# A change to a kernel

A Trainium2 kernel in raw Bass. Each change is traced through the code before it is run; then its result is given, and at the end why.

## The inputs

From the reference program:

~~~python
kernel_name = 'mk_vit_tower_d1_tok_img512_r4_66f744'
~~~

The reference program's inputs, by name, type and shape:

~~~text
x: float32 [64, 3, 112, 112]
L0_tok_W_patch: float32 [768, 128]
L0_tok_b_patch: float32 [128]
L0_tok_pos_embed: float32 [1, 49, 128]
L0_tok_W_coord: float32 [128, 8]
L0_tok_b_coord: float32 [8]
L0_tok_W_spinor: float32 [128, 4]
L0_tok_b_spinor: float32 [4]
L0_tok_W_embed: float32 [8, 128]
L0_tok_b_embed: float32 [128]
L0_tok_ln_gamma: float32 [128]
L0_tok_ln_beta: float32 [128]
L0_tok_W_out: float32 [128, 128]
L0_tok_b_out: float32 [128]
L0_attn_W: float32 [384, 128]
L0_attn_b: float32 [384]
L0_ffn_router_w: float32 [128, 4]
L0_ffn_router_b: float32 [4]
L0_ffn_enc_w1: float32 [4, 128, 256]
L0_ffn_enc_b1: float32 [4, 256]
L0_ffn_enc_w2: float32 [4, 256, 256]
L0_ffn_enc_b2: float32 [4, 256]
L0_ffn_enc_g: float32 [4, 256]
L0_ffn_enc_beta: float32 [4, 256]
L0_ffn_attn_in_w: float32 [4, 256, 768]
L0_ffn_attn_in_b: float32 [4, 768]
L0_ffn_attn_out_w: float32 [4, 256, 256]
L0_ffn_attn_out_b: float32 [4, 256]
L0_ffn_lstm_wi_f: float32 [4, 256, 1024]
L0_ffn_lstm_wh_f: float32 [4, 256, 1024]
L0_ffn_lstm_b_f: float32 [4, 1024]
L0_ffn_lstm_wi_b: float32 [4, 256, 1024]
L0_ffn_lstm_wh_b: float32 [4, 256, 1024]
L0_ffn_lstm_b_b: float32 [4, 1024]
L0_ffn_sig_w1: float32 [4, 512, 256]
L0_ffn_sig_b1: float32 [4, 256]
L0_ffn_sig_w2: float32 [4, 256, 256]
L0_ffn_sig_b2: float32 [4, 256]
L0_ffn_tan_w1: float32 [4, 512, 256]
L0_ffn_tan_b1: float32 [4, 256]
L0_ffn_tan_w2: float32 [4, 256, 256]
L0_ffn_tan_b2: float32 [4, 256]
L0_ffn_dec_w1: float32 [4, 256, 256]
L0_ffn_dec_b1: float32 [4, 256]
L0_ffn_dec_w2: float32 [4, 256, 128]
L0_ffn_dec_b2: float32 [4, 128]
L0_ffn_dec_g: float32 [4, 128]
L0_ffn_dec_beta: float32 [4, 128]
~~~

## The kernel

This version passes the check below. Parts that the changes do not touch are left out, as marked.

~~~python
from contextlib import ExitStack
import numpy as np
import concourse.bass as bass
from concourse import mybir
ALU = mybir.AluOpType
ACT = mybir.ActivationFunctionType
AX = mybir.AxisListType
F32 = mybir.dt.float32
BF16 = mybir.dt.bfloat16
P = 128
NB = 64
T = 49
N = NB * T
BC = 8
CH = BC * T
NCH = N // CH
# ... lines 17 to 22 stand in the diff
DF = 256
NH = 16
DH = DF // NH
TP = 64
# ... lines 27 to 31 left out
ENC_COLS = [("w1", 256), ("w2", 512), ("aiw", 1536), ("aow", 512), ("b1", 2), ("b2", 2), ("g", 2),
            ("beta", 2), ("bq", 2), ("bk", 2), ("bv", 2), ("bo", 2)]
DEC_COLS = [("sw1", 1024), ("tw1", 1024), ("sw2", 512), ("tw2", 512), ("dw1", 512), ("dw2", 256),
# ... lines 35 to 40 left out
    return sum(w for _, w in cols)
# ... lines 42 to 47 left out
class Steps:
    def __init__(self, sem, names):
        self.sem, self.names = sem, names.split()
        self.count = len(self.names)
    def before(self, it, shift=0):
        return it * self.count + (shift * self.count + 1)
    def after(self, it, name, shift=0):
        return it * self.count + (shift * self.count + self.names.index(name) + 2)
TOK_STEPS = ("embed addpos coord coordb sq2 proj man mul add mean center square var sqrt recip norm affine "
             "out store")
GRU_STEPS = ("mean center square var sqrt recip norm pre prebias preh hbias relu abs exp ln soft diff gates "
# ... lines 59 to 72 stand in the diff
        def sb(name, shape, dt=F32):
            return ctx.enter_context(nc.sbuf_tensor(name, shape, dt))
        def sem(name):
            return ctx.enter_context(nc.semaphore(name))
        memory = sb("memory", [P, 4 * N])
        hidden = sb("hidden", [P, 2 * N + 16])
        mixed = sb("mixed", [P, 2 * N])
# ... lines 80 to 83 left out
        lstm_sb = sb("lstm_sb", [P, LSTM_COLS])
        dec_sb = sb("dec_sb", [P, width(DEC_COLS)])
        const_sb = sb("const_sb", [P, width(CONST_COLS)])
        avg = sb("avg", [P, P])
        sel_sb = sb("sel_sb", [P, P])
# ... lines 89 to 97 stand in the diff
        enc = views(enc_sb, ENC_COLS)
        dec = views(dec_sb, DEC_COLS)
        tok = views(lstm_sb, TOK_COLS)
# ... lines 101 to 112 left out
        def bank(b, w=CH, rows=P):
            return ps[0:rows, b, 0:w]
        def two(b):
            return ps[:, b:b + 2, 0:CH]
        def tile(ap, m, w=CH):
            return ap[:, m * w:(m + 1) * w]
        def carve(base, start, *widths):
            got, at = [], start
            for w in widths:
                got.append(base[:, at:at + w])
                at += w
            return got, at
        def cols(i, s):
            return bass.ds(i * (STREAMS * CH) + s * CH, CH)
        patches_in, tokw_in, enc_in, lstm_in, lstmb_in, dec_in, saved = (
            sem(x) for x in ("patches_in", "tokw_in", "enc_in", "lstm_in", "lstmb_in", "dec_in", "saved"))
        clear, eps_set = sem("clear"), sem("eps_set")
        passed = sem("passed_pe"), sem("passed_pool")
        G = nc.gpsimd
# ... lines 132 to 134 left out
        en = [Steps(sem(f"enc_step{s}"), ENC_STEPS) for s in S4]
        ai = [Steps(sem(f"attin_step{s}"), IN_STEPS) for s in (0, 1)]
        ao = [Steps(sem(f"attout_step{s}"), OUT_STEPS) for s in (0, 1)]
        pr = [Steps(sem(f"pair_step{s}"), PAIR_STEPS) for s in (0, 1)]
        mk = [Steps(sem(f"mask_step{s}"), MASK_STEPS) for s in (0, 1)]
        su = [Steps(sem(f"sum_step{s}"), SUM_STEPS) for s in (0, 1)]
        de = [Steps(sem(f"dec_step{s}"), DEC_STEPS) for s in S4]
# ... lines 142 to 148 stand in the diff
        gates = sem("gates")
        v_cleared = sem("v_cleared")
        c_new, ig_new = sem("c_new"), sem("ig_new")
        c_tanh = sem("c_tanh")
        h_new = sem("h_new")
# ... lines 154 to 162 left out
        enc_space = [slots(memory, s * N, 2, 2, 1, 2) for s in S4]
        dec_space = [slots(base, start, 1, 1, 1, 2, 2)
                     for base, start in ((hidden, 0), (hidden, N), (mixed, 0), (mixed, N))]
        (km0, km1, prob0, prob1, pt0, pt1, rec0, rec1, hc0, hc1, vodd, mx0, mx1, ot0, ot1), att_end = carve(
            memory, 0, 1568, 1568, 1024, 1024, 784, 784, 196, 196, 2 * CH + 32, 2 * CH + 32, BC * 8 * 32, 16, 16, 2 * CH, 2 * CH)
        assert att_end <= 4 * N
        (qs0, qs1, ks0, ks1), _ = carve(dec_sb, 0, 2 * CH + 16, 2 * CH + 16, 2 * CH, 2 * CH)
# ... lines 170 to 172 left out
        rec = [rec0, rec1]
        mx = [mx0, mx1]
        vb = [v.rearrange("p (b h c) -> p b h c", b=BC, h=8) for v in (vbd[:, :], vodd)]
# ... lines 176 to 187 stand in the diff
            sp.dma_start(const_sb[:, :], consts).then_inc(tokw_in, 16)
            sp.dma_start(lstm_sb[:, 0:tw], tokw).then_inc(tokw_in, 16)
            sp.dma_start(wembed_sb, wembed).then_inc(tokw_in, 16)
            sp.dma_start(bcoord_sb, bcoord).then_inc(tokw_in, 16)
            sp.dma_start(bspin_sb, bspin).then_inc(tokw_in, 16)
            sp.dma_start(rb_sb, rbias.partition_broadcast(P)).then_inc(tokw_in, 16)
            sp.dma_start(mem4, patches[:, 0:4, :]).then_inc(patches_in, 16)
            sp.dma_start(mix2, patches[:, 4:6, :]).then_inc(patches_in, 16)
            with sp.Fori(0, E) as e:
                for c in (0, 1):
                    sp.wait_ge(ao[c].sem, ao[c].before(e * LOOPS))
                sp.dma_start(enc_sb[:, :], encw[e]).then_inc(enc_in, 16)
                for s in S4:
# ... lines 201 to 209 stand in the diff
                sp.wait_ge(de[s].sem, de[s].before(E * ITERS))
            sp.dma_start(out, acc[:, :]).then_inc(saved, 16)
            sp.wait_ge(saved, 16)
        @block.tensor
        def _(pe):
            def mm(o, l, r, start=True, stop=True, **kw):
                return pe.matmul(o, l, r, start=start, stop=stop, **kw)
            def average(st, it, need, s, m, x, k):
                pe.wait_ge(st[s].sem, st[s].after(it, need))
                for j in range(k):
                    last = mm(bank(2 * s + m), avg[:, :], tile(x, j), j == 0, j == k - 1)
                last.then_inc(st[s].sem, 1)
            def product(st, s, w, stride, rhs, k, ms=(0, 1)):
                for m in ms:
                    for j in range(k):
                        last = mm(bank(2 * s + m), w[:, j * stride + m * P:j * stride + (m + 1) * P], rhs(j),
                                  j == 0, j == k - 1)
# ... lines 227 to 233 stand in the diff
                    product(tk, s, tok["wp"], P, lambda j: mem4[:, j, cols(i, s)] if j < 4 else mix2[:, j - 4, cols(i, s)],
                            KP, (0,))
                for s in S4:
# ... lines 237 to 239 left out
                    mm(bank(2 * s, rows=4), tok["ws"], raw).then_inc(tk[s].sem, 1)
# ... lines 241 to 250 left out
                    pe.wait_ge(tk[s].sem, tk[s].after(i, "affine"))
# ... lines 252 to 261 left out
                    pe.wait_ge(gr[s].sem, gr[s].after(i, "norm"))
# ... lines 263 to 267 left out
            with pe.Fori(0, ITERS) as i:
# ... lines 269 to 273 left out
                for need, k in (("norm", 0), ("bias", 2)):
                    for s in S4:
                        pe.wait_ge(fi[s].sem, fi[s].after(i, need))
                        mm(bank(2 * s), wrep[:, k, :], xn[:, cols(i, s)])
                        mm(bank(2 * s + 1), wrep[:, k + 1, :], xn[:, cols(i, s)]).then_inc(fi[s].sem, 1)
            for s in S4:
                pe.wait_ge(fi[s].sem, fi[s].before(ITERS))
            with pe.Fori(0, E) as e:
                pe.wait_ge(enc_in, e * 16 + 16)
# ... lines 283 to 298 stand in the diff
                    for m in (0, 1):
                        for k in (0, 1):
                            at = k * 3 * DF + w0 + m * P
                            last = mm(bank(6 + m), enc["aiw"][:, at:at + P], hc[c][:, k, 0:CH], k == 0, k == 1)
                    last.then_inc(st.sem, 1)
                def project_q(c, it, shift):
                    pe.wait_ge(ai[c].sem, ai[c].after(it, "copy", shift))
                    project(c, 0, ai[c])
                def project_k(c, it, shift):
                    pe.wait_ge(ai[c].sem, ai[c].after(it, "qevac", shift))
                    project(c, DF, ai[c])
                def project_v(c, it, shift):
                    pe.wait_ge(ai[c].sem, ai[c].after(it, "kevac", shift))
                    for p in range(4):
                        for k in (0, 1):
                            for h in (0, 1):
                                b0 = (2 * p + h) * T
                                last = mm(ps[64 * h:64 * h + 64, 6 + p // 2, (p % 2) * DF:(p % 2 + 1) * DF],
# ... lines 317 to 324 stand in the diff
                                      tile(ot[c], k), k == 0, k == 1)
                    last.then_inc(ao[c].sem, 1)
                def scores(u, pit, shift):
                    c, p, st, b = u // 4 % 2, u % 4, pr[u % 2], 3 * (u % 2)
                    pe.wait_ge(mk[u % 2].sem, mk[u % 2].after(pit, "maskp", shift))
                    pe.wait_ge(st.sem, st.before(pit, shift))
                    for m in (0, 1):
                        for h in (0, 1):
                            b0 = m * CH + (2 * p + h) * T
                            last = mm(ps[64 * h:64 * h + 64, b + m, 0:CH], qs[c][:, b0:b0 + TP],
# ... lines 335 to 344 left out
                def weigh(u, pit, shift):
                    c, p, st, b = u // 4 % 2, u % 4, su[u % 2], 3 * (u % 2) + 2
                    pe.wait_ge(pr[u % 2].sem, pr[u % 2].after(pit, "turned", shift))
                    pe.wait_ge(st.sem, st.before(pit, shift))
                    for m in (0, 1):
                        for h in (0, 1):
                            for q in range(4):
                                at = m * 2 * T + h * T
                                mm(ps[32 * q:32 * q + 32, b, at:at + T], vb[c][:, 2 * p + h, 4 * m + q, :],
                                   probT[u % 2][:, 4 * m + q, h * T:(h + 1) * T])
                    for q in range(4):
                        last = mm(ps[32 * q:32 * q + 32, b, 4 * T:8 * T], const["onesbd"], probT[u % 2][:, q::4, :])
                    last.then_inc(st.sem, 1)
                def slot(i, u, first, final):
                    c, p = u // 4, u % 4
                    cit, pit = e * LOOPS + i, e * (2 * SLOTS) + i * (SLOTS // 2)
# ... lines 361 to 373 stand in the diff
                        project_k(*nxt)
# ... lines 375 to 385 stand in the diff
                project_q(0, e * LOOPS, 0)
                project_k(0, e * LOOPS, 0)
                project_v(0, e * LOOPS, 0)
                for u in range(SLOTS):
                    slot(0, u, True, False)
                with pe.Fori(1, LOOPS - 1) as i:
                    for u in range(SLOTS):
                        slot(i, u, False, False)
                for u in range(SLOTS):
# ... lines 395 to 409 stand in the diff
                                last = mm(ps[64 * d:64 * d + 64, 2 * par + half, :], xs4[:, par, k, 64 * d:64 * d + 64],
                                          wl[:, 2 * d, k, half * 512:half * 512 + 512], False, False,
                                          skip_group_check=True)
                            if half == 1 and k == 0 and between:
                                between()
                    last.then_inc(z_in, 1)
                def step(t, par, last_step=False):
                    pe.wait_ge(h_kept, e * (T + 1) + t + 1)
                    for half in (0, 1):
                        for k in (0, 1):
                            for d in (0, 1):
                                last = mm(ps[64 * d:64 * d + 64, 2 * par + half, :], hT2[:, k, 64 * d:64 * d + 64],
# ... lines 422 to 434 left out
                with pe.Fori(0, T // 2) as i:
                    step(i * 2, 0)
                    step(i * 2 + 1, 1)
                step(T - 1, 0, last_step=True)
# ... lines 439 to 448 stand in the diff
                        product(de, s, dec["tw1"], DF, lambda j: mem4[:, j, cols(i, s)], 4)
                    for need, w, src in (("trelu", "sw2", 3), ("sig", "tw2", 4), ("gate", "dw1", 3)):
                        for s in S4:
                            pe.wait_ge(de[s].sem, de[s].after(it, need))
                            product(de, s, dec[w], DF, lambda j: tile(dec_space[s][src], j), 2)
                    for s in S4:
# ... lines 455 to 463 stand in the diff
        @block.vector
        def _(dve):
            V = nc.vector
            def ts(o, i, a, b, op0, op1=None):
                return V.tensor_scalar(o, i, a, b, op0, op1) if op1 else V.tensor_scalar(o, i, a, None, op0)
            def center(st, it, s, x, src, need="mean", b=0):
                dve.wait_ge(st[s].sem, st[s].after(it, need))
                V.tensor_tensor(x, src, bank(2 * s + b), ALU.subtract).then_inc(st[s].sem, 1)
            def recip(st, it, s, rs):
                dve.wait_ge(st[s].sem, st[s].after(it, "sqrt"))
                V.reciprocal(rs, rs).then_inc(st[s].sem, 1)
            def norm(st, it, s, x, rs, k, o=None):
                dve.wait_ge(st[s].sem, st[s].after(it, "recip"))
# ... lines 477 to 490 stand in the diff
            dve.wait_ge(tokw_in, 96)
# ... lines 492 to 498 stand in the diff
                    dve.wait_ge(tk[s].sem, tk[s].after(i, "embed"))
                    V.tensor_tensor(raw.rearrange("p (b t) -> p b t", t=T),
                                    bank(2 * s).rearrange("p (b t) -> p b t", t=T),
                                    tok["pos"].unsqueeze(1).broadcast_to([P, BC, T]), ALU.add).then_inc(tk[s].sem, 1)
# ... lines 503 to 554 left out
            with dve.Fori(0, ITERS) as i:
# ... lines 556 to 587 left out
                for s in S4:
                    x, rs, lo, m1 = fin_space[s]
                    dve.wait_ge(fi[s].sem, fi[s].after(i, "recw"))
                    for k in range(E):
                        r = 32 * k
                        last = V.tensor_tensor(routed[r:r + 1, cols(i, s)], lo[r:r + 1, k * CH:(k + 1) * CH],
# ... lines 594 to 606 stand in the diff
                        norm(en, it, s, enc_space[s][0], enc_space[s][2], 2)
                for s in S4:
                    dve.wait_ge(en[s].sem, en[s].before(e * ITERS, ITERS))
                def q_evac(c, it, shift):
                    dve.wait_ge(ai[c].sem, ai[c].after(it, "q", shift))
                    for m in (0, 1):
                        last = ts(tile(qs[c], m), bank(6 + m), enc["bq"][:, m:m + 1], DH ** -0.5, ALU.add, ALU.mult)
# ... lines 614 to 628 stand in the diff
                        dve.wait_ge(pr[u % 2].sem, pr[u % 2].after(pit, "scores", shift - 1))
                    if p == 0:
                        dve.wait_ge(ai[c].sem, ai[c].after(cit, "kevac", cshift))
                    kk = ks[c][:, 2 * p * T:2 * (p + 1) * T].rearrange("p (b t) -> p b t", b=2)
                    V.tensor_tensor(masked[u % 2][:, 0, :, :, :], kk.unsqueeze(2).broadcast_to([P, 2, 8, T]),
                                    const["mask"].unsqueeze(1).unsqueeze(3).broadcast_to([P, 2, 8, T]),
                                    ALU.mult).then_inc(mk[u % 2].sem, 1)
                def finish_pair(u, pit, shift):
                    c, p, st, b = u // 4 % 2, u % 4, su[u % 2], 3 * (u % 2) + 2
                    dve.wait_ge(st.sem, st.after(pit, "pv", shift))
                    V.reciprocal(rec[u % 2], ps[:, b, 4 * T:8 * T]).then_inc(st.sem, 1)
                    dve.wait_ge(st.sem, st.after(pit, "recip", shift))
# ... lines 641 to 652 stand in the diff
                    has_next = not (final and c == 1)
                    sc = two(b).rearrange("p m (h t) -> p m h t", t=T)
                    mx3 = mx[u % 2].rearrange("p (m h) -> p m h", m=2)
                    if not (final and u == SLOTS - 1):
                        mask((u + 1) % SLOTS, cit, (u + 1) // SLOTS, pit, None if first and u == 0 else (u + 1) // 2)
                    dve.wait_ge(st.sem, st.after(pit, "scores", u // 2))
                    V.tensor_reduce(mx3, sc, AX.X, ALU.max).then_inc(st.sem, 1)
                    dve.wait_ge(st.sem, st.after(pit, "max", u // 2))
                    V.tensor_tensor(prob[u % 2][:, :, 0:T].rearrange("p (m h) t -> p m h t", m=2), sc,
# ... lines 662 to 673 stand in the diff
                q_evac(0, e * LOOPS, 0)
                mask(0, e * LOOPS, 0, None, None)
                dve.wait_ge(v_cleared, e + 1)
                v_evac(0, e * LOOPS, 0)
                for u in range(SLOTS):
                    slot(0, u, True, False)
                with dve.Fori(1, LOOPS - 1) as i:
                    for u in range(SLOTS):
                        slot(i, u, False, False)
# ... lines 683 to 707 stand in the diff
                    dve.wait_ge(gates, k * 3 + 1)
                    V.tensor_tensor(cell[:, :], cell[:, :], gate[:, DF:2 * DF], ALU.mult).then_inc(c_new, 1)
                    dve.wait_ge(gates, k * 3 + 2)
                    V.tensor_tensor(gate[:, 0:DF], gate[:, 0:DF], gate[:, 2 * DF:3 * DF], ALU.mult).then_inc(ig_new, 1)
                    dve.wait_ge(c_new, k * 2 + 1)
                    dve.wait_ge(ig_new, k + 1)
# ... lines 714 to 723 stand in the diff
                        x, sq, rs, a, b = dec_space[s]
# ... lines 725 to 735 stand in the diff
                        V.tensor_tensor(y, y, bank(2 * s + 1), ALU.mult).then_inc(de[s].sem, 1)
                    for s in S4:
                        y = dec_space[s][1]
                        dve.wait_ge(de[s].sem, de[s].after(it, "mulw"))
                        V.tensor_tensor(acc[:, cols(i, s)], acc[:, cols(i, s)], y, ALU.add).then_inc(de[s].sem, 1)
        @block.scalar
        def _(act):
            A = nc.scalar.activation
            ID = ACT.Identity
            def square(st, it, s, sq, x):
                act.wait_ge(st[s].sem, st[s].after(it, "center"))
                A(sq, x, ACT.Square).then_inc(st[s].sem, 1)
            def deviation(st, it, s, rs, m, scale=1.0):
                act.wait_ge(st[s].sem, st[s].after(it, "var"))
                A(rs, bank(2 * s + m), ACT.Sqrt, bias=eps[:, 0:1], scale=scale).then_inc(st[s].sem, 1)
            def evac(st, it, s, need, o, bias, func=ID):
                act.wait_ge(st[s].sem, st[s].after(it, need))
                for m in (0, 1):
                    last = A(tile(o, m), bank(2 * s + m), func, bias=bias[:, m:m + 1])
                last.then_inc(st[s].sem, 1)
# ... lines 756 to 770 left out
                    act.wait_ge(tk[s].sem, tk[s].after(i, "norm"))
# ... lines 772 to 774 left out
                    A(acc[:, cols(i, s)], bank(2 * s), ID, bias=tok["bo"]).then_inc(tk[s].sem, 1)
# ... lines 776 to 792 left out
                    act.wait_ge(gr[s].sem, gr[s].after(i, "relu"))
# ... lines 794 to 808 left out
            with act.Fori(0, ITERS) as i:
# ... lines 810 to 817 left out
                for s in S4:
                    lo = fin_space[s][2]
                    act.wait_ge(fi[s].sem, fi[s].after(i, "shift"))
                    A(lo, lo, ACT.Exp).then_inc(fi[s].sem, 1)
            with act.Fori(0, E) as e:
                with act.Fori(0, ITERS) as i:
                    it = e * ITERS + i
# ... lines 825 to 833 stand in the diff
                        act.wait_ge(en[s].sem, en[s].after(it, "norm"))
                        for m in (0, 1):
                            last = A(hid2[:, m, cols(i, s)], tile(enc_space[s][0], m), ID,
                                     bias=enc["beta"][:, m:m + 1], scale=enc["g"][:, m:m + 1])
                        last.then_inc(en[s].sem, 1)
                def k_evac(c, it, shift):
                    act.wait_ge(ai[c].sem, ai[c].after(it, "k", shift))
# ... lines 841 to 846 stand in the diff
                        last = A(mix2[:, m, bass.ds(chunk, CH)], bank(6 + m), ID, bias=enc["bo"][:, m:m + 1])
                    last.then_inc(ao[c].sem, 1)
                def slot(i, u, first, final):
                    c, p, st, b = u // 4, u % 4, pr[u % 2], 3 * (u % 2)
                    cit, pit = e * LOOPS + i, e * (2 * SLOTS) + i * (SLOTS // 2)
                    act.wait_ge(st.sem, st.after(pit, "shift", u // 2))
                    A(prob[u % 2][:, :, 0:T], prob[u % 2][:, :, 0:T], ACT.Exp).then_inc(st.sem, 1)
                    if p == 1 and not (first and c == 0):
# ... lines 855 to 865 stand in the diff
                    for u in range(SLOTS):
                        slot(i, u, False, False)
                for u in range(SLOTS):
                    slot(LOOPS - 1, u, False, True)
                store_out(1, e * LOOPS, LOOPS - 1, (NCH - 1) * CH)
                def lstm_step(t, par):
                    k = e * T + t
                    act.wait_ge(z_lo, k + 1)
                    A(gate[:, 0:2 * DF], ps[:, 2 * par, :], ACT.Sigmoid).then_inc(gates, 1)
                    act.wait_ge(z_hi, k + 1)
# ... lines 876 to 882 stand in the diff
                lstm_step(T - 1, 0)
                with act.Fori(0, ITERS) as i:
                    it = e * ITERS + i
                    for need, o, w, func in (("s1", 3, "sb1", ACT.Relu), ("t1", 4, "tb1", ACT.Relu),
                                             ("s2", 3, "sb2", ACT.Sigmoid), ("t2", 4, "tb2", ACT.Tanh),
                                             ("d1", 4, "db1", ACT.Relu)):
                        for s in S4:
# ... lines 890 to 900 stand in the diff
                          scale=dec["g"]).then_inc(de[s].sem, 1)
        @block.gpsimd
        def _(pool):
            G.memset(eps[:, :], EPS).then_inc(eps_set, 1)
            with pool.Fori(0, E) as e:
                def copy_chunk(c, it, shift, chunk):
                    pool.wait_ge(ai[c].sem, ai[c].before(it, shift))
                    held(pool)
                    for k in (0, 1):
                        last = G.tensor_copy(hc[c][:, k, :], hidden[:, bass.ds(chunk + k * N, CH + 16)])
# ... lines 911 to 952 left out
                with pool.Fori(0, T // 2 - 1) as i:
                    for par in (0, 1):
                        save(i * 2 + par)
                        pool.wait_ge(z_in, e * T + i * 2 + (par + 1))
                        held(pool)
                        turn(i * 2 + (par + 2), par)
                save(T - 3)
                pool.wait_ge(z_in, e * T + T - 2)
                held(pool)
# ... lines 962 to 968 stand in the diff
        if a.ndim == 2:
            a = a[:, :, None]
        e, r, w = a.shape
        parts.append(a.reshape(e, r // P, P, w).transpose(0, 2, 1, 3).reshape(e, P, -1))
    return np.ascontiguousarray(np.concatenate(parts, axis=2))
def kernel(**inputs):
# ... lines 975 to 988 left out
    consts = np.concatenate(
        [np.eye(P, dtype=f), np.kron(np.eye(8, dtype=f), np.ones((DH, 1), f)),
         np.kron(np.eye(2, dtype=f), np.ones((TP, DH), f))], axis=1)
    selw = np.zeros((E, P, P), f)
# ... lines 993 to 1003 stand in the diff
        "selw": selw, "encw": encw, "lstmw": lstmw, "lstmb": lstmb, "decw": decw,
    }
    arrays = {k: np.ascontiguousarray(v) for k, v in arrays.items()}
# ... lines 1007 to 1013 left out
~~~

## The check

Each version is built for the chip and then run in the instruction-level simulator with its race detector on. The run must end, and the outputs must be finite and agree with the reference within bounds. A version can fail by a data race, a semaphore race, a deadlock, NaN or inf, wrong values, a read of memory that it has not written, or a refusal by the build. The simulator fills memory that was never written with NaN and refuses most reads of bytes that still belong to an earlier tile.

## Change 1, to the kernel above

~~~diff
--- before.py
+++ after.py
@@ -17,6 +17,7 @@
 STREAMS = 4
 S4 = range(STREAMS)
 ITERS = NCH // STREAMS
+SPLIT_CHUNK = 4
 SLOTS = 8
 LOOPS = NCH // 2
 E = 4
@@ -59,14 +60,14 @@
              "gh ready")
 FIN_STEPS = ("mean center square var sqrt recip norm route bias route2 bias2 max1 max2 shift exp sum1 sum2 "
              "recw weight")
-ENC_STEPS = "w1 relu w2 bias mean center square var sqrt recip norm affine"
-IN_STEPS = "copy q qevac k kevac v vevac"
-OUT_STEPS = "addbv out store"
+ENC_STEPS = "w1 relu w2 bias square var sqrt recip norm affine"
+IN_STEPS = "copy q qevac k kevac v vfirst vlast"
+OUT_STEPS = "out store"
 MASK_STEPS = "maskv maskp"
 PAIR_STEPS = "scores max shift exp turn turned"
 SUM_STEPS = "pv recip norm"
-DEC_STEPS = ("s1 srelu t1 trelu s2 sig t2 tanh gate d1 drelu d2 bias mean center square var sqrt recip norm "
-             "affine route mulw add")
+DEC_STEPS = ("s1 srelu t1 trelu s2 sig t2 tanh gate d1 drelu d2 square var sqrt recip norm affine route "
+             "mulw add")
 def build(nc, patches, tokw, wembed, bcoord, bspin, rbias, consts, selw, encw, lstmw, lstmb, decw, out):
     ctx = ExitStack()
     with ctx:
@@ -89,9 +90,10 @@
         vbd = sb("vbd", [P, BC * 8 * 32])
         cell = sb("cell", [P, DF])
         hstep = sb("hstep", [P, DF])
-        tcell = sb("tcell", [P, DF])
         eps = sb("eps", [P, 1])
-        ones3 = sb("ones3", [P, TP], BF16)
+        ones_fb = sb("ones_fb", [P, 2, TP], BF16)
+        bias3 = sb("bias3", [P, 4 * DF], BF16)
+        rowsum = sb("rowsum", [P, 4])
         ps = ctx.enter_context(nc.psum_tensor("ps", [P, 8, 512], F32))
         const = views(const_sb, CONST_COLS)
         ident = const["ident"]
@@ -142,7 +144,12 @@
         scan = sem("scan")
         SCAN = 4
         bias_split = sem("bias_split")
-        SPLIT = 7
+        SPLIT = 6
+        bias_products = sem("bias_products")
+        enc_prep = sem("enc_prep")
+        dec_mean = sem("dec_mean")
+        dec_prep = sem("dec_prep")
+        PREP = 4
         x_turned = sem("x_turned")
         z_in = sem("z_in")
         z_lo, z_hi = sem("z_lo"), sem("z_hi")
@@ -176,12 +183,20 @@
         hc = [v.rearrange("p (k n) -> p k n", k=2) for v in (hc0, hc1)]
         qs, ks = (qs0, qs1), (ks0, ks1)
         ot = (ot0, ot1)
-        (b32, btmp, b3f, gate, xs, hT), _ = carve(hidden, 0, 2048, 1024, 1024, 1024, 512, 256)
+        (b32, btmp), _ = carve(mixed, SPLIT_CHUNK * CH, 4 * DF, 2 * DF)
         btmp = btmp.bitcast(BF16)
-        bias3 = b3f.bitcast(BF16)
+        (gate, xs, hT), _ = carve(hidden, 0, 4 * DF, 4 * P, DF)
         xs4 = xs.rearrange("p (r k c) -> p r k c", r=2, k=2)
         hT2 = hT.rearrange("p (k c) -> p k c", k=2)
         wl = lstm_sb[:, :].rearrange("p (w k n) -> p w k n", w=4, k=2)
+        def v_places(c, half, copy):
+            for h in (0, 1):
+                for o in (0, 1):
+                    src = ps[64 * h:64 * h + 64, 6 + half, :].rearrange(
+                        "p (b g o d) -> p b g o d", b=2, g=8, o=2)[:, :, :, o, :]
+                    last = copy(vb[c][64 * o:64 * o + 64, 4 * half + h:4 * half + h + 3:2, :,
+                                      DH * o:DH * (o + 1)], src)
+            return last
         block = ctx.enter_context(nc.Block())
         @block.sync
         def _(sp):
@@ -201,9 +216,11 @@
                     sp.wait_ge(fi[s].sem, fi[s].before(ITERS))
                 sp.wait_ge(h_saved, e * (2 * T) + 1)
                 sp.dma_start(lstm_sb[:, :], lstmw[e]).then_inc(lstm_in, 16)
+                for s in S4:
+                    sp.wait_ge(de[s].sem, de[s].before(e * ITERS))
+                sp.dma_start(b32, lstmb[e]).then_inc(lstmb_in, 16)
                 for c in (0, 1):
                     sp.wait_ge(ao[c].sem, ao[c].before((e + 1) * LOOPS))
-                sp.dma_start(b32, lstmb[e].partition_broadcast(P)).then_inc(lstmb_in, 16)
                 sp.dma_start(dec_sb[:, :], decw[e]).then_inc(dec_in, 16)
                 sp.dma_start(sel_sb[:, :], selw[e]).then_inc(dec_in, 16)
             for s in S4:
@@ -227,7 +244,7 @@
                 last.then_inc(st[s].sem, 1)
             pe.wait_ge(tokw_in, 96)
             pe.wait_ge(patches_in, 32)
-            pe.wait_ge(clear, 2)
+            pe.wait_ge(clear, 5)
             with pe.Fori(0, ITERS) as i:
                 for s in S4:
                     pe.wait_ge(tk[s].sem, tk[s].before(i))
@@ -283,16 +300,23 @@
                 for s in S4:
                     pe.wait_ge(de[s].sem, de[s].before(e * ITERS))
                 held(pe)
+                for k in (0, 1):
+                    mm(ps[:, 7, 0:1], avg[:, :], enc["b2"][:, k:k + 1], k == 0, k == 1)
+                for m in (0, 1):
+                    for k in (0, 1):
+                        last = mm(ps[:, 7, 2 + m:3 + m], enc["aow"][:, k * DF + m * P:k * DF + (m + 1) * P],
+                                  enc["bv"][:, k:k + 1], k == 0, k == 1)
+                last.then_inc(bias_products, 1)
                 with pe.Fori(0, ITERS) as i:
                     it = e * ITERS + i
                     for s in S4:
                         pe.wait_ge(en[s].sem, en[s].before(it))
+                        if s == 3:
+                            pe.wait_ge(enc_prep, e * PREP + PREP)
                         product(en, s, enc["w1"], 0, lambda j: xn[:, cols(i, s)], 1)
                     for s in S4:
                         pe.wait_ge(en[s].sem, en[s].after(it, "relu"))
                         product(en, s, enc["w2"], DF, lambda j: tile(enc_space[s][3], j), 2)
-                    for s in S4:
-                        average(en, it, "bias", s, 0, enc_space[s][0], 2)
                     for s in S4:
                         average(en, it, "square", s, 1, enc_space[s][1], 2)
                 def project(c, w0, st):
@@ -317,8 +341,9 @@
                                           hc[c][:, k, b0:b0 + TP],
                                           enc["aiw"][:, k * 3 * DF + 2 * DF:(k + 1) * 3 * DF], k == 0, k == 1)
                     last.then_inc(ai[c].sem, 1)
-                def project_out(c, it, shift):
-                    pe.wait_ge(ao[c].sem, ao[c].after(it, "addbv", shift))
+                def project_out(c, pit, pshift):
+                    for q in (0, 1):
+                        pe.wait_ge(su[q].sem, su[q].after(pit, "norm", pshift))
                     for m in (0, 1):
                         for k in (0, 1):
                             last = mm(bank(6 + m), enc["aow"][:, k * DF + m * P:k * DF + (m + 1) * P],
@@ -361,13 +386,15 @@
                     scores(u, pit, u // 2)
                     nxt = (1 - c, cit, c)
                     has_next = not (final and c == 1)
+                    if p == 0 and not (first and u == 0):
+                        weigh((u - 1) % SLOTS, pit, (u - 1) // 2)
                     if p == 0 and has_next:
-                        pe.wait_ge(ai[c].sem, ai[c].after(cit, "vevac"))
+                        pe.wait_ge(ai[c].sem, ai[c].after(cit, "vlast"))
                         project_q(*nxt)
                     if p == 1 and not (first and c == 0):
                         if has_next:
                             pe.wait_ge(ai[1 - c].sem, ai[1 - c].after(cit, "qevac", c))
-                        project_out(1 - c, cit, c - 1)
+                        project_out(1 - c, pit, u // 2 - 1)
                     if p == 2 and has_next:
                         if not (first and c == 0):
                             pe.wait_ge(ao[1 - c].sem, ao[1 - c].after(cit, "store", c - 1))
@@ -375,11 +402,11 @@
                     if p == 3 and has_next:
                         project_v(*nxt)
                     if u == 1:
-                        pe.wait_ge(ai[0].sem, ai[0].after(cit, "vevac"))
+                        pe.wait_ge(ai[0].sem, ai[0].after(cit, "vlast"))
                     if u == 5:
-                        pe.wait_ge(ai[1].sem, ai[1].after(cit, "vevac"))
-                    if not (first and u == 0):
-                        weigh((u - 1) % SLOTS, pit, (u - 1) // 2)
+                        pe.wait_ge(ai[1].sem, ai[1].after(cit, "vlast"))
+                    if p != 0:
+                        weigh(u - 1, pit, (u - 1) // 2)
                     turn_probs(u, pit, u // 2)
                 for s in S4:
                     pe.wait_ge(en[s].sem, en[s].before(e * ITERS, ITERS))
@@ -395,15 +422,15 @@
                     slot(LOOPS - 1, u, False, True)
                 weigh(SLOTS - 1, e * (2 * SLOTS), 2 * SLOTS - 1)
                 pe.wait_ge(ao[0].sem, ao[0].after(e * LOOPS, "store", LOOPS - 1))
-                project_out(1, e * LOOPS, LOOPS - 1)
+                project_out(1, e * (2 * SLOTS), 2 * SLOTS - 1)
                 pe.wait_ge(lstm_in, e * 16 + 16)
                 pe.wait_ge(bias_split, e * SPLIT + SPLIT)
                 def input_part(t, par, between=None):
                     pe.wait_ge(x_turned, e * T + t + 1)
                     for half in (0, 1):
                         for d in (0, 1):
-                            mm(ps[64 * d:64 * d + 64, 2 * par + half, :], ones3[:, :],
-                               bias3[:, d * 1024 + half * 512:d * 1024 + half * 512 + 512],
+                            mm(ps[64 * d:64 * d + 64, 2 * par + half, :], ones_fb[:, d, :],
+                               bias3[:, half * 512:half * 512 + 512],
                                True, False, skip_group_check=True)
                         for k in (0, 1):
                             for d in (0, 1):
@@ -439,10 +466,13 @@
                 pe.wait_ge(dec_in, e * 32 + 32)
                 pe.wait_ge(h_saved, e * (2 * T) + 2 * T + 1)
                 held(pe)
+                mm(ps[:, 7, 0:1], avg[:, :], dec["db2"]).then_inc(dec_mean, 1)
                 with pe.Fori(0, ITERS) as i:
                     it = e * ITERS + i
                     for s in S4:
                         pe.wait_ge(de[s].sem, de[s].before(it))
+                        if s == 3:
+                            pe.wait_ge(dec_prep, e * PREP + PREP)
                         product(de, s, dec["sw1"], DF, lambda j: mem4[:, j, cols(i, s)], 4)
                     for s in S4:
                         pe.wait_ge(de[s].sem, de[s].after(it, "srelu"))
@@ -455,9 +485,7 @@
                         pe.wait_ge(de[s].sem, de[s].after(it, "drelu"))
                         product(de, s, dec["dw2"], P, lambda j: tile(dec_space[s][4], j), 2, (0,))
                     for s in S4:
-                        average(de, it, "bias", s, 1, dec_space[s][0], 1)
-                    for s in S4:
-                        average(de, it, "square", s, 0, dec_space[s][1], 1)
+                        average(de, it, "square", s, 1, dec_space[s][1], 1)
                     for s in S4:
                         pe.wait_ge(de[s].sem, de[s].after(it, "affine"))
                         mm(bank(2 * s + 1), sel_sb[:, :], routed[:, cols(i, s)]).then_inc(de[s].sem, 1)
@@ -477,14 +505,27 @@
                 x3 = x.rearrange("p (k n) -> p k n", k=k)
                 V.tensor_tensor(x3 if o is None else o, x3, rs.unsqueeze(1).broadcast_to([P, k, CH]),
                                 ALU.mult).then_inc(st[s].sem, 1)
+            def centre(prep, e, w, wide):
+                w3 = w.rearrange("p (k n) -> p k n", k=2)
+                n = e * PREP
+                V.tensor_reduce(rowsum[:, 0:2], w3, AX.X, ALU.add).then_inc(prep, 1)
+                dve.wait_ge(prep, n + 1)
+                ts(rowsum[:, 2:4], rowsum[:, 0:2], 1.0 / wide, None, ALU.mult).then_inc(prep, 1)
+                dve.wait_ge(prep, n + 2)
+                V.tensor_tensor(w3, w3, rowsum[:, 2:4].unsqueeze(2).broadcast_to([P, 2, wide]),
+                                ALU.subtract).then_inc(prep, 1)
             V.memset(avg[:, :], 1.0 / P)
             V.memset(hidden[:, 2 * N:2 * N + 16], 0.0)
             V.memset(vbd[:, :], 0.0)
             V.memset(routed[:, :], 0.0)
-            V.memset(ones3[:, :], 0.0).then_inc(clear, 1)
+            V.memset(ones_fb[:, :, :], 0.0).then_inc(clear, 1)
             dve.wait_ge(clear, 1)
             for r in (0, 32, 64):
-                V.memset(ones3[r:r + 1, :], 1.0)
+                V.memset(ones_fb[r:r + 2, 1, :], 1.0)
+                V.memset(ones_fb[r:r + 1, 0, :], 1.0).then_inc(clear, 1)
+            dve.wait_ge(clear, 4)
+            for r in (0, 32, 64):
+                V.memset(ones_fb[r:r + 1, 1, :], 0.0)
             started = [st.sem for st in tk + gr + fi + en + ai + ao + pr + mk + su + de] + [h_saved]
             for c, first in enumerate(started):
                 V.memset(cell[:, c:c + 1], 0.0).then_inc(first, 1)
@@ -492,7 +533,7 @@
             V.memset(ones4, 1.0)
             V.tensor_copy(wrep, tok["wr"].unsqueeze(2).broadcast_to([P, E, P]))
             ts(tok["pos"], tok["pos"], tok["bp"], None, ALU.add).then_inc(clear, 1)
-            dve.wait_ge(clear, 2)
+            dve.wait_ge(clear, 5)
             with dve.Fori(0, ITERS) as i:
                 for s in S4:
                     raw = tok_space[s][3]
@@ -594,13 +635,20 @@
                                                x[r:r + 1, :], ALU.mult)
                     last.then_inc(fi[s].sem, 1)
             with dve.Fori(0, E) as e:
+                dve.wait_ge(enc_in, e * 16 + 16)
+                centre(enc_prep, e, enc["w2"], DF)
+                dve.wait_ge(bias_products, e + 1)
+                V.scalar_tensor_tensor(out=enc["b2"], in0=ps[:, 7, 0:1].broadcast_to([P, 2]), scalar=-0.5,
+                                       in1=enc["b2"], op0=ALU.mult, op1=ALU.add)
+                V.tensor_tensor(enc["bo"], enc["bo"], ps[:, 7, 2:4], ALU.add).then_inc(enc_prep, 1)
                 with dve.Fori(0, ITERS) as i:
                     it = e * ITERS + i
                     for s in S4:
-                        x3 = enc_space[s][0].rearrange("p (k n) -> p k n", k=2)
-                        dve.wait_ge(en[s].sem, en[s].after(it, "mean"))
-                        V.scalar_tensor_tensor(out=x3, in0=bank(2 * s).unsqueeze(1).broadcast_to([P, 2, CH]),
-                                               scalar=-0.5, in1=x3, op0=ALU.mult, op1=ALU.add).then_inc(en[s].sem, 1)
+                        dve.wait_ge(en[s].sem, en[s].after(it, "w2"))
+                        for m in (0, 1):
+                            last = ts(tile(enc_space[s][0], m), bank(2 * s + m), enc["b2"][:, m:m + 1], None,
+                                      ALU.add)
+                        last.then_inc(en[s].sem, 1)
                     for s in S4:
                         recip(en, it, s, enc_space[s][2])
                     for s in S4:
@@ -614,15 +662,7 @@
                     last.then_inc(ai[c].sem, 1)
                 def v_evac(c, it, shift):
                     dve.wait_ge(ai[c].sem, ai[c].after(it, "v", shift))
-                    for half in (0, 1):
-                        for h in (0, 1):
-                            for o in (0, 1):
-                                src = ps[64 * h:64 * h + 64, 6 + half, :].rearrange(
-                                    "p (b g o d) -> p b g o d", b=2, g=8, o=2)[:, :, :, o, :]
-                                last = V.tensor_copy(
-                                    vb[c][64 * o:64 * o + 64, 4 * half + h:4 * half + h + 3:2, :, DH * o:DH * (o + 1)],
-                                    src)
-                    last.then_inc(ai[c].sem, 1)
+                    v_places(c, 0, V.tensor_copy).then_inc(ai[c].sem, 1)
                 def mask(u, cit, cshift, pit, shift):
                     c, p = u // 4 % 2, u % 4
                     if shift is not None:
@@ -641,12 +681,22 @@
                     o = ot[c].rearrange("p (m n) -> p m n", m=2)[:, :, 2 * p * T:2 * (p + 1) * T]
                     V.tensor_tensor(o, ps[:, b, 0:4 * T].rearrange("p (m n) -> p m n", m=2),
                                     rec[u % 2].rearrange("p (m n) -> p m n", m=2), ALU.mult).then_inc(st.sem, 1)
-                def add_bv(c, pit, shift):
-                    for q in (0, 1):
-                        dve.wait_ge(su[q].sem, su[q].after(pit, "norm", shift))
-                    for m in (0, 1):
-                        last = ts(tile(ot[c], m), tile(ot[c], m), enc["bv"][:, m:m + 1], None, ALU.add)
-                    last.then_inc(ao[c].sem, 1)
+                def split_bias(step):
+                    if step == 0:
+                        dve.wait_ge(lstmb_in, e * 16 + 16)
+                    else:
+                        dve.wait_ge(bias_split, e * SPLIT + step)
+                    if step % 2 == 0:
+                        V.tensor_copy(btmp, b32).then_inc(bias_split, 1)
+                    else:
+                        r = 16 * (step - 1)
+                        V.tensor_copy(bias3[r:r + 32, :], btmp[r:r + 32, :])
+                        if step == 1:
+                            V.tensor_copy(bias3[96:128, :], btmp[96:128, :])
+                        if step < SPLIT - 1:
+                            V.tensor_tensor(b32, b32, btmp, ALU.subtract).then_inc(bias_split, 1)
+                        else:
+                            V.memset(cell[:, :], 0.0).then_inc(bias_split, 1)
                 def slot(i, u, first, final):
                     c, p, st, b = u // 4, u % 4, pr[u % 2], 3 * (u % 2)
                     cit, pit = e * LOOPS + i, e * (2 * SLOTS) + i * (SLOTS // 2)
@@ -662,12 +712,12 @@
                                     mx3.unsqueeze(3).broadcast_to([P, 2, 8, T]), ALU.subtract).then_inc(st.sem, 1)
                     if p == 0 and has_next:
                         q_evac(1 - c, cit, c)
+                    if p == 3 and has_next:
+                        v_evac(1 - c, cit, c)
                     if not (first and u == 0):
                         finish_pair((u - 1) % SLOTS, pit, (u - 1) // 2)
-                    if p == 0 and not (first and c == 0):
-                        add_bv(1 - c, pit, (u - 1) // 2)
-                    if p == 3 and has_next:
-                        v_evac(1 - c, cit, c)
+                    if first and 1 <= u <= SPLIT:
+                        split_bias(u - 1)
                 for c in (0, 1):
                     V.memset(prob[c][:, :, T:TP], 0.0)
                     V.memset(qs[c][:, 2 * CH:2 * CH + 16], 0.0)
@@ -683,25 +733,8 @@
                 for u in range(SLOTS):
                     slot(LOOPS - 1, u, False, True)
                 finish_pair(SLOTS - 1, e * (2 * SLOTS), 2 * SLOTS - 1)
-                add_bv(1, e * (2 * SLOTS), 2 * SLOTS - 1)
-                dve.wait_ge(lstmb_in, e * 16 + 16)
-                n = e * SPLIT
-                V.tensor_copy(btmp, b32).then_inc(bias_split, 1)
-                dve.wait_ge(bias_split, n + 1)
-                V.tensor_copy(bias3[0:32, :], btmp[0:32, :])
-                V.tensor_copy(bias3[96:128, :], btmp[96:128, :])
-                V.tensor_tensor(b32, b32, btmp, ALU.subtract).then_inc(bias_split, 1)
-                dve.wait_ge(bias_split, n + 2)
-                V.tensor_copy(btmp, b32).then_inc(bias_split, 1)
-                dve.wait_ge(bias_split, n + 3)
-                V.tensor_copy(bias3[32:64, :], btmp[32:64, :])
-                V.tensor_tensor(b32, b32, btmp, ALU.subtract).then_inc(bias_split, 1)
-                dve.wait_ge(bias_split, n + 4)
-                V.tensor_copy(btmp, b32).then_inc(bias_split, 1)
-                dve.wait_ge(bias_split, n + 5)
-                V.tensor_copy(bias3[64:96, :], btmp[64:96, :]).then_inc(bias_split, 1)
-                V.memset(cell[:, :], 0.0).then_inc(bias_split, 1)
-                dve.wait_ge(bias_split, n + SPLIT)
+                for c in (0, 1):
+                    dve.wait_ge(ai[c].sem, ai[c].before((e + 1) * LOOPS))
                 V.memset(hT, 0.0).then_inc(h_kept, 1)
                 with dve.Fori(0, T) as t:
                     k = e * T + t
@@ -714,10 +747,14 @@
                     V.tensor_tensor(cell[:, :], cell[:, :], gate[:, 0:DF], ALU.add).then_inc(c_new, 1)
                     dve.wait_ge(c_tanh, k + 1)
                     dve.wait_ge(gates, k * 3 + 3)
-                    V.tensor_tensor(hstep[:, :], gate[:, 3 * DF:], tcell[:, :], ALU.mult).then_inc(h_new, 1)
+                    V.tensor_tensor(hstep[:, :], gate[:, 3 * DF:], hstep[:, :], ALU.mult).then_inc(h_new, 1)
                     dve.wait_ge(h_turned, k + 1)
                     dve.wait_ge(h_saved, k * 2 + 1)
                     V.tensor_copy(hT, ps[:, 4, 0:DF]).then_inc(h_kept, 1)
+                dve.wait_ge(dec_in, e * 32 + 32)
+                centre(dec_prep, e, dec["dw2"], P)
+                dve.wait_ge(dec_mean, e + 1)
+                V.tensor_tensor(dec["db2"], dec["db2"], ps[:, 7, 0:1], ALU.subtract).then_inc(dec_prep, 1)
                 with dve.Fori(0, ITERS) as i:
                     it = e * ITERS + i
                     for s in S4:
@@ -725,11 +762,11 @@
                         dve.wait_ge(de[s].sem, de[s].after(it, "tanh"))
                         V.tensor_tensor(a, a, b, ALU.mult).then_inc(de[s].sem, 1)
                     for s in S4:
-                        center(de, it, s, dec_space[s][0], dec_space[s][0], b=1)
-                    for s in S4:
                         recip(de, it, s, dec_space[s][2])
                     for s in S4:
-                        norm(de, it, s, dec_space[s][0], dec_space[s][2], 1)
+                        dve.wait_ge(de[s].sem, de[s].after(it, "recip"))
+                        V.scalar_tensor_tensor(out=dec_space[s][0], in0=bank(2 * s), scalar=dec["db2"],
+                                               in1=dec_space[s][2], op0=ALU.add, op1=ALU.mult).then_inc(de[s].sem, 1)
                     for s in S4:
                         y = dec_space[s][1]
                         dve.wait_ge(de[s].sem, de[s].after(it, "route"))
@@ -825,9 +862,8 @@
                     for s in S4:
                         evac(en, it, s, "w1", enc_space[s][3], enc["b1"], ACT.Relu)
                     for s in S4:
-                        evac(en, it, s, "w2", enc_space[s][0], enc["b2"])
-                    for s in S4:
-                        square(en, it, s, enc_space[s][1], enc_space[s][0])
+                        act.wait_ge(en[s].sem, en[s].after(it, "bias"))
+                        A(enc_space[s][1], enc_space[s][0], ACT.Square).then_inc(en[s].sem, 1)
                     for s in S4:
                         deviation(en, it, s, enc_space[s][2], 1, scale=0.5)
                     for s in S4:
@@ -841,6 +877,9 @@
                     for m in (0, 1):
                         last = A(tile(ks[c], m), bank(6 + m), ID, bias=enc["bk"][:, m:m + 1])
                     last.then_inc(ai[c].sem, 1)
+                def v_evac(c, it, shift):
+                    act.wait_ge(ai[c].sem, ai[c].after(it, "v", shift))
+                    v_places(c, 1, lambda o, i: A(o, i, ACT.Copy)).then_inc(ai[c].sem, 1)
                 def store_out(c, it, shift, chunk):
                     act.wait_ge(ao[c].sem, ao[c].after(it, "out", shift))
                     for m in (0, 1):
@@ -855,11 +894,15 @@
                         store_out(1 - c, cit, c - 1, i * (2 * CH) + (c - 1) * CH)
                     if p == 2 and not (final and c == 1):
                         k_evac(1 - c, cit, c)
+                    if p == 3 and not (final and c == 1):
+                        v_evac(1 - c, cit, c)
                     act.wait_ge(st.sem, st.after(pit, "turn", u // 2))
                     src = ps[:, b:b + 2, :].rearrange("p m (hb t) -> p m hb t", t=TP)[:, :, :, 0:T]
                     A(probT[u % 2].rearrange("p (m h) (b t) -> p m (h b) t", m=2, b=2), src,
                       ACT.Copy).then_inc(st.sem, 1)
                 k_evac(0, e * LOOPS, 0)
+                act.wait_ge(v_cleared, e + 1)
+                v_evac(0, e * LOOPS, 0)
                 for u in range(SLOTS):
                     slot(0, u, True, False)
                 with act.Fori(1, LOOPS - 1) as i:
@@ -876,7 +919,7 @@
                     A(gate[:, 2 * DF:3 * DF], ps[:, 2 * par + 1, 0:DF], ACT.Tanh).then_inc(gates, 1)
                     A(gate[:, 3 * DF:], ps[:, 2 * par + 1, DF:], ACT.Sigmoid).then_inc(gates, 1)
                     act.wait_ge(c_new, k * 2 + 2)
-                    A(tcell[:, :], cell[:, :], ACT.Tanh).then_inc(c_tanh, 1)
+                    A(hstep[:, :], cell[:, :], ACT.Tanh).then_inc(c_tanh, 1)
                 with act.Fori(0, T // 2) as i:
                     lstm_step(i * 2, 0)
                     lstm_step(i * 2 + 1, 1)
@@ -890,11 +933,9 @@
                             evac(de, it, s, need, dec_space[s][o], dec[w], func)
                     for s in S4:
                         act.wait_ge(de[s].sem, de[s].after(it, "d2"))
-                        A(dec_space[s][0], bank(2 * s), ID, bias=dec["db2"]).then_inc(de[s].sem, 1)
-                    for s in S4:
-                        square(de, it, s, dec_space[s][1], dec_space[s][0])
-                    for s in S4:
-                        deviation(de, it, s, dec_space[s][2], 0)
+                        A(dec_space[s][1], bank(2 * s), ACT.Square, bias=dec["db2"]).then_inc(de[s].sem, 1)
+                    for s in S4:
+                        deviation(de, it, s, dec_space[s][2], 1)
                     for s in S4:
                         act.wait_ge(de[s].sem, de[s].after(it, "norm"))
                         A(dec_space[s][1], dec_space[s][0], ID, bias=dec["beta"],
@@ -962,7 +1003,7 @@
                 turn(T - 1, 0)
                 save(T - 2)
                 save(T - 1)
-def pack(inputs, names, rows):
+def pack(inputs, names):
     parts = []
     for name in names:
         a = np.asarray(inputs["L0_ffn_" + name])
@@ -993,11 +1034,12 @@
     for k in range(E):
         selw[k, 32 * k] = 1.0
     encw = pack(inputs, ["enc_w1", "enc_w2", "attn_in_w", "attn_out_w", "enc_b1", "enc_b2", "enc_g", "enc_beta",
-                         "attn_in_b", "attn_out_b"], 0)
+                         "attn_in_b", "attn_out_b"])
     decw = pack(inputs, ["sig_w1", "tan_w1", "sig_w2", "tan_w2", "dec_w1", "dec_w2", "sig_b1", "sig_b2", "tan_b1",
-                         "tan_b2", "dec_b1", "dec_b2", "dec_g", "dec_beta"], 0)
-    lstmw = pack(inputs, ["lstm_wi_f", "lstm_wh_f", "lstm_wi_b", "lstm_wh_b"], 0)
-    lstmb = np.concatenate([np.asarray(inputs["L0_ffn_lstm_b_f"]), np.asarray(inputs["L0_ffn_lstm_b_b"])], axis=1)
+                         "tan_b2", "dec_b1", "dec_b2", "dec_g", "dec_beta"])
+    lstmw = pack(inputs, ["lstm_wi_f", "lstm_wh_f", "lstm_wi_b", "lstm_wh_b"])
+    lstmb = np.stack([np.asarray(inputs["L0_ffn_lstm_b_f"]), np.asarray(inputs["L0_ffn_lstm_b_b"])], axis=1)
+    lstmb = np.tile(lstmb, (1, P // 2, 1))
     arrays = {
         "patches": patches, "tokw": tokw, "wembed": t["W_embed"], "bcoord": t["b_coord"][:, None],
         "bspin": t["b_spinor"][:, None], "rbias": np.asarray(inputs["L0_ffn_router_b"]), "consts": consts,
~~~

### Trace

1. Hunks in order.
- `SPLIT_CHUNK = 4`; the step lists lose mean/center/addbv, IN gains `vfirst vlast`.
- `tcell`, `ones3` go; `ones_fb`, `bias3` (bf16 [P,1024]), `rowsum` come.
- SPLIT 6; new semaphores `bias_products`, `enc_prep`, `dec_mean`, `dec_prep`; PREP 4.
- `b32`, `btmp` move to `mixed`; `gate`, `xs`, `hT` to the start of `hidden`; `v_places` added.
- SP: `lstmb` DMA earlier, behind `de`.
- PE: `clear` 5; bias products into bank 7; `project_out` waits on `su`; `weigh` moved at p==0; bias matmul with `ones_fb`; decoder mean into bank 7.
- DVE: `centre`, `ones_fb` memsets, encoder bias, half `v_evac`, `split_bias`, `hstep` in place, decoder norm from PSUM.
- ACT: square, `v_evac` half 1, tanh into `hstep`, decoder square, deviation on bank 2s+1.
- Host: `lstmb` stacked and tiled.

2. `clear`: 1 (zero memset) + 3 (loop) + 1 (`ts` on pos) = 5, matching both waits. The memsets `ones_fb[r:r+1,1,:] = 0` follow `wait_ge(clear, 4)`, so they land after the 1.0 writes. Result: plane 0 has ones on rows 0, 32, 64; plane 1 on rows 1, 33, 65. Start partitions are 0/32/64, legal.

3. Host layout: `lstmb` becomes [E,128,1024], even partitions forward, odd backward. Steps 1, 3, 5 give r = 0, 32, 64; rows 96:128 are written at step 1. All 128 rows of `bias3` are written, and plane d picks the three terms of direction d. Increments: six per expert, each step waiting `e*6+step`. Values agree.

4. `b32` location: CH = 392, start 1568; `b32` is `mixed[1568:2592]`, `btmp` is 2592:3104, below N = 3136. That covers chunks 4 to 7 of `mix2[:,0]`. Earlier users include the decoder spaces (SP waits `de.before(e*ITERS)`) and, for e=0, the front phases (SP waits `fi.before(ITERS)`). Does `store_out` overwrite it too early? Chunk 4 is stored at i=2, u=5 (chunk `2*784+0`). The split runs in i=0, u=1..6. ACT's slot at i=2 waits on DVE's later `shift` increments on `pr`, which come after the split in the DVE stream. This ordering rests on an increment on a later DVE instruction that ACT waits for; it holds.

5. `bias3` rewrite for e+1 against PE reads in LSTM e: the decoder chain lies between. `cell` memset at step 5 similarly comes after `c_tanh` waits. Closed by `de`.

6. Bank 7 in the encoder prologue. PE waits `enc_in` and `de.before(e*ITERS)` (for e=0, `fi.before(ITERS)`), so bank 7 is free. Groups: column 0 (two matmuls), then 2, then 3, each finished before the next start flag; clearing touches bits, not data. DVE reads columns 0, 2, 3 after `bias_products`; column 1 is never read. PE's s=3 product writes banks 6, 7 only after `enc_prep` reaches 4e+4. Counts: three in `centre` plus one = 4. The `w2` products follow that wait in PE order.

7. Values: column 0 is mean(b2 tile 0)+mean(tile 1); times −0.5 gives minus the mean over 256. `centre` reduces each weight row over its 256 outputs (`product` indexes `j*DF + m*P`), which centres the output. `bo += aow^T bv` equals the removed `add_bv`. Decoder: `dw2` [P,2,128], mean over 128, `db2` centred once per expert after a fresh DMA.

8. Same-engine read of `enc["b2"]`: the `scalar_tensor_tensor` has no increment of its own. The loop read follows `en.after("w2")`, which for s=0 comes after PE passed `enc_prep` 4, raised by the next DVE instruction. The passing code's `last.then_inc` pattern relies on the same property, and the Trainium skill, "PSUM — Partial Sum Buffer", gives the VectorE queue as strict FIFO. ACT reads `bo` only much later, through `en`. Is `rowsum` reuse ordered? Inside `centre` the waits on `prep` n+1 and n+2 order it; between calls, DVE's later step waits follow PE's wait on the fourth `enc_prep` or `dec_prep` increment.

9. `prep` waits: in `centre`, values n+1 and n+2 can only come from DVE in order. The third and fourth increments are both DVE; only n+4 is awaited. Unambiguous.

10. `ai` counts: IN has 8 steps: pool 1, PE 3, qevac, kevac, and two v increments = 8. `vfirst` and `vlast` come from DVE and ACT in either order, but only `vlast` (both) and `before` are awaited in the printed lines. DVE reads bank 6, ACT bank 7: different banks, no collision. Their `vb` writes cover b indices {h,h+2} and {4+h,6+h}, disjoint. Slice `4+1:8:2` stays within BC = 8.

11. ACT writing `vb[1-c]` at p=3: the last reader is `weigh` of the previous chunk, issued at p=0, before `project_v` on PE, whose increment ACT waits for. DVE's `v_evac` ahead of `finish_pair`: `project_v` precedes `weigh(u-1)` on PE and needs only `kevac`; no cycle. ACT's `v_evac` sits between exp and the `turn` wait; `project_v` does not need `turned` of u. ACT prologue waits `v_cleared`.

12. `project_out(1-c, pit, u//2-1)`: u=5 gives shift 1, covering units 2 (su0) and 3 (su1), the last of chunk 0. u=1 gives −1, units 6, 7 of the previous trip. Final: `e*16` + 15, the last pair; E-stride 16 = LOOPS·4. `weigh(4)` is issued at u=5 after `project_out`, and `finish_pair(3)` depends on `weigh(3)` at u=4: no cycle. Does the new `ot` write race the PE read? `ot[0]` is rewritten by unit 0 of the next trip, after `weigh(0)`, later on PE than `project_out`. At the expert boundary the encoder intervenes. `ao` now counts 2 steps with `out`, `store`; banks 6/7 remain guarded by the `qevac` and `store` waits.

13. `hT` is now `hidden[1536:1792]`, live hidden data read by `copy_chunk`. DVE waits `ai.before((e+1)*LOOPS)` before the memset, which covers every copy. `gate` and `xs` are written after `x_turned`/`z_lo`; the pool's wait before its first turn is in left-out lines.

14. `hstep`: ACT writes at k after `c_new` 2k+2, which DVE raises after waiting `h_turned` of step k−1 (PE's read done). Does the pool's `save` read `hstep`? Its body is left out. DVE's wait `h_saved >= 2k+1` before overwriting `hT` at step k guards the saves of step k−1 only at that point, which fits `save` reading `hT`; for `hstep`, the old write at k preceded that wait as well, behind only saves k−2. So `save` cannot depend on `hstep` in the passing version.

15. Decoder bank 7: PE writes after `h_saved` final; DVE reads after `dec_mean`; s=3 waits `dec_prep`. `centre` runs after `dec_in`. Variance goes to bank 2s+1, d2 stays in bank 2s until norm; ACT square precedes the DVE read by the chain. `route` writes 2s+1 after `affine`. DEC count 20 matches the increments. The norm has one PSUM tensor input; legal. `db2` read by ACT is ordered via the PE wait on `dec_prep`.

16. Space: +2048 (`bias3`) +128 +16 −1024 bytes per partition; the total cannot be formed from the printed lines.

17. Weighing: no fault found on the printed lines. Remaining risks are space and the unseen pool code. The riskiest new access is `b32` in `mixed`, closed by SP's `de.before(e*ITERS)` wait and the `pr` chain before chunk 4's store. A pass is expected.

Verdict before the run: it passes the check (chance of passing: 66 in 100).

### Result

The version passed the check.

## Why change 1 passed

A near version failed with a data race:

~~~text
PsumBankConflict: PSUM bank conflict (core 0): Activation READ(ps) and the earlier DVE READ(ps) both use PSUM bank 0, partitions 0-31, and nothing orders them: the earlier instruction is DVE instruction #274 and engine Activation is only synchronized with DVE instructions through #273.
[cut]
~~~

From that version to this one (the hunks that bear on the fault; 3 others are left out):

~~~diff
--- before.py
+++ after.py
@@ -61,6 +61,6 @@
 FIN_STEPS = ("mean center square var sqrt recip norm route bias route2 bias2 max1 max2 shift exp sum1 sum2 "
              "recw weight")
-ENC_STEPS = "w1 relu w2 square bias var sqrt recip norm affine"
-IN_STEPS = "copy q qevac k kevac v veven vodd"
+ENC_STEPS = "w1 relu w2 bias square var sqrt recip norm affine"
+IN_STEPS = "copy q qevac k kevac v vfirst vlast"
 OUT_STEPS = "out store"
 MASK_STEPS = "maskv maskp"
@@ -190,7 +190,7 @@
         hT2 = hT.rearrange("p (k c) -> p k c", k=2)
         wl = lstm_sb[:, :].rearrange("p (w k n) -> p w k n", w=4, k=2)
-        def v_places(c, o, copy):
-            for half in (0, 1):
-                for h in (0, 1):
+        def v_places(c, half, copy):
+            for h in (0, 1):
+                for o in (0, 1):
                     src = ps[64 * h:64 * h + 64, 6 + half, :].rearrange(
                         "p (b g o d) -> p b g o d", b=2, g=8, o=2)[:, :, :, o, :]
@@ -863,5 +863,6 @@
                         evac(en, it, s, "w1", enc_space[s][3], enc["b1"], ACT.Relu)
                     for s in S4:
-                        evac(en, it, s, "w2", enc_space[s][1], enc["b2"], ACT.Square)
+                        act.wait_ge(en[s].sem, en[s].after(it, "bias"))
+                        A(enc_space[s][1], enc_space[s][0], ACT.Square).then_inc(en[s].sem, 1)
                     for s in S4:
                         deviation(en, it, s, enc_space[s][2], 1, scale=0.5)
~~~

The weakest place is the encoder's `w2` result in PSUM. PE writes `bank(2 * s + m)`, and two engines need it: DVE to add `b2`, ACT to square it. Here only DVE reads PSUM, after `en[s].after(it, "w2")`. ACT waits on `en[s].after(it, "bias")` and squares the SBUF copy `enc_space[s][0]`.

The near version had ACT run `evac(en, it, s, "w2", enc_space[s][1], enc["b2"], ACT.Square)`. ACT and DVE then both waited only for `w2` and read banks 2s and 2s+1 with no order between them. For s=0, m=0 that is bank 0, as in the message. DVE instruction #274 is likely one of the `ts(...)` bias additions; the message names no line.

The rule is in the message, and the Trainium skill, "PSUM — Partial Sum Buffer", agrees: two engines on one bank and quadrant collide, read against read included, and readers can get wrong data.

The `v_places` hunk removes a second case of the same kind. Split by `o`, both engines read banks 6 and 7 after `v` alone (not run to that point). Split by `half`, DVE reads bank 6 and ACT bank 7.

The pass is a simulator result; the chip was not run.

The trace in hindsight. No step examined the place where the near version broke: the encoder square, ordered by the `bias` wait. Steps 10 and 15 applied the bank rule to `v_places` and the decoder; step 17 ranked `b32` as riskiest.

Step 15 is false: "DEC count 20". `DEC_STEPS` has 21 names, matching PE 8, ACT 8, DVE 5. Step 3, "each step waiting `e*6+step`", is false for step 0, which waits on `lstmb_in` at `e * 16 + 16`. Step 13 has the order of `xs` reversed: PE waits for `x_turned` before it reads `xs4`, so that increment follows the write of `xs`.

Steps 13 and 14 rested on left-out pool lines, step 16 on an unformed total. The result settles these for the build and the simulator: space suffices and no race was reported.

To carry over. When a change lets ScalarE and VectorE both consume one matmul result, list the PSUM bank each reads and the wait each has: two reads behind the same producer wait collide, unless something orders one after the other, such as a wait, or they use different banks or quadrants.
